# A change to a kernel

A Trainium2 kernel in raw Bass. Each change is traced through the code before it is run; then its result is given, and at the end why.

## The inputs

From the reference program:

~~~python
kernel_name = 'mk_seq_postln_d2_jaxref_r4_d88a14'
~~~

The reference program's inputs, by name, type and shape:

~~~text
L0_attn_x: float32 [4, 2048, 256]
L0_attn_Wq: float32 [256, 256]
L0_attn_bq: float32 [256]
L0_attn_Wk: float32 [256, 256]
L0_attn_bk: float32 [256]
L0_attn_Wv: float32 [256, 256]
L0_attn_bv: float32 [256]
L0_attn_Wo: float32 [256, 256]
L0_attn_bo: float32 [256]
L0_attn_orf: float32 [64, 16]
L0_ffn_w_gate: float32 [704, 256]
L0_ffn_w_up: float32 [704, 256]
L0_ffn_w_down: float32 [256, 704]
L1_attn_wq: float32 [256, 256]
L1_attn_wk_a: float32 [64, 256]
L1_attn_wk_b: float32 [256, 64]
L1_attn_wv_a: float32 [64, 256]
L1_attn_wv_b: float32 [256, 64]
L1_attn_wo: float32 [256, 256]
L1_ffn_w_router: float32 [256, 8]
L1_ffn_wi: float32 [8, 256, 1024]
L1_ffn_wo: float32 [8, 1024, 256]
~~~

## The kernel

This version passes the check below. Parts that the changes do not touch are left out, as marked.

~~~python
from contextlib import ExitStack
import numpy as np
import concourse.bass as bass
from concourse import mybir
F32 = mybir.dt.float32
BF16 = mybir.dt.bfloat16
I32 = mybir.dt.int32
U32 = mybir.dt.uint32
ALU = mybir.AluOpType
ACT = mybir.ActivationFunctionType
AX = mybir.AxisListType.X
P = 128
NT = 64
D = 256
CH = 16
EPS_LN = 1e-5
# ... lines 17 to 22 left out
class Queue:
    def __init__(self, sem):
        self.sem, self.items = sem, []
    def do(self, fn):
        d = Done(self.sem)
        self.items.append((fn, d))
        return d
    def wait(self, *dones):
        for d in dones:
            if d is not None:
                d.needed = True
                self.items.append((None, d))
    def number(self):
        n = 0
        for fn, d in self.items:
            if fn is not None and d.needed and d.sem is self.sem:
                n += 1
                d.value = n
    def emit(self, eng):
        seen = {}
        for fn, d in self.items:
            if fn is None:
# ... lines 45 to 47 left out
            else:
                ins = fn(eng)
                if d.sem is not self.sem:
                    ins.then_inc(d.sem, 16)
                elif d.needed:
                    ins.then_inc(d.sem, 1)
class Dmas:
    def __init__(self, queue, sems):
        self.queue, self.sems, self.n, self.last = queue, sems, 0, [None] * len(sems)
    def start(self, fn):
# ... lines 58 to 60 left out
        if self.last[i] is not None:
# ... lines 62 to 64 left out
        self.queue.items.append((fn, d))
# ... lines 66 to 72 left out
def program(nc, t, ctx):
    def sb(name, shape, dt=F32):
        return ctx.enter_context(nc.sbuf_tensor(name, shape, dt))
    def sem(name):
        return ctx.enter_context(nc.semaphore(name))
    def dram(name, shape, dt=F32):
        return nc.dram_tensor(name, shape, dt, kind="Internal").ap()
    PE, AC, VE, PO, SP = (Queue(sem(n)) for n in ("s_pe", "s_act", "s_dve", "s_pool", "s_sp"))
    dma = Dmas(SP, [sem(f"s_d{i}") for i in range(24)])
# ... lines 82 to 97 stand in the diff
        w = (w + 7) // 8 * 8
        v = arena[:, top[0]:top[0] + w]
        top[0] += w
        assert top[0] <= ARENA, top[0]
        if dt != F32:
            v = v.bitcast(dt)
        v = v[:, 0:n]
        if len(shape) == 3:
            v = v.rearrange("p (a b) -> p a b", a=shape[1])
        elif len(shape) == 4:
            v = v.rearrange("p (a b c) -> p a b c", a=shape[1], b=shape[2])
        elif len(shape) == 5:
            v = v.rearrange("p (a b c d) -> p a b c d", a=shape[1], b=shape[2], c=shape[3])
        return v
    def load(dst, src):
        return dma.start(lambda e: e.dma_start(dst, src))
    def copy(q, dst, src):
        if q is AC:
            return AC.do(lambda e: e.activation(dst, src, ACT.Copy))
        return q.do(lambda e: e.tensor_copy(dst, src))
    def mm(out, a, b, start=True, stop=True, skip=False):
        return PE.do(lambda e: e.matmul(out, a, b, start=start, stop=stop, skip_group_check=skip))
    def tr(out, a, n=P):
        return PE.do(lambda e: e.transpose(out, a, ident[0:n, 0:n]))
    def tt(q, out, a, b, op):
        return q.do(lambda e: e.tensor_tensor(out, a, b, op))
    def ts(q, out, a, s1, s2, op0, op1=None):
        if op1 is None:
            return q.do(lambda e: e.tensor_scalar(out, a, s1, None, op0))
        return q.do(lambda e: e.tensor_scalar(out, a, s1, s2, op0, op1))
    def stt(out, a, s, b, op0, op1):
        return VE.do(lambda e: e.scalar_tensor_tensor(out=out, in0=a, scalar=s, in1=b, op0=op0, op1=op1))
    def red(out, a, op, **k):
        return VE.do(lambda e: e.tensor_reduce(out, a, AX, op, **k))
    def act(out, a, f, bias=0.0, scale=1.0):
        return AC.do(lambda e: e.activation(out, a, f, bias=bias, scale=scale))
    ready = {}
# ... lines 135 to 146 stand in the diff
        for j in range(4):
# ... lines 148 to 163 stand in the diff
    def quant(x, n, sc, rs, xn, c, done, split=True, out=None):
        b = n // 16
        blk = lambda v: v.rearrange("p (b k) -> p b k", k=16)
        wide = lambda v: v.unsqueeze(2).to_broadcast([P, b, 16])
        VE.wait(*done)
        d = red(rs, blk(x), ALU.max, apply_absolute_value=True)
        VE.wait(d)
        d = ts(VE, sc, rs, 1.0 / 6.0, 1e-12, ALU.mult, ALU.max)
        VE.wait(d)
        d = VE.do(lambda e: e.reciprocal(rs, sc))
        VE.wait(d)
        d = ts(VE, rs, rs, 1.0 - 2.0 ** -24, None, ALU.mult)
        VE.wait(d)
        d = tt(VE, blk(xn), blk(x), wide(rs), ALU.mult)
        VE.wait(d)
        d = ts(VE, c.bitcast(I32), xn.bitcast(I32), 0x7F800000, None, ALU.bitwise_and)
        VE.wait(d)
        d = ts(VE, c, c, 1.0, MAGIC, ALU.max, ALU.mult)
        q = PO if split else VE
        q.wait(d)
        d = tt(q, xn, xn, c, ALU.add)
        q.wait(d)
        d = tt(q, xn, xn, c, ALU.subtract)
        VE.wait(d)
        out = xn if out is None else out
        return tt(VE, blk(out), blk(xn), wide(sc), ALU.mult)
# ... lines 190 to 192 left out
    mark0 = top[0]
# ... lines 194 to 198 left out
    zero = VE.do(lambda e: e.memset(W[:, :], 0.0))
    for name, dst in (("wg", wgT), ("wu", wuT), ("wd", wdT)):
        SP.wait(zero if name == "wg" else q)
        if name == "wd":
            d = [load(W[:, 0:1408].rearrange("p (a b) -> p a b", a=2), t["wd"].rearrange("(a p) b -> p a b", p=P))]
        else:
            d = [load(W[:, 0:1280].rearrange("p (a b) -> p a b", a=5), t[name][0:640, :].rearrange("(a p) b -> p a b", p=P)),
                 load(W[0:64, 1280:1536], t[name][640:704, :])]
        q = quant(W[:, :], 1536, wsc, wrs, wxn, wc, d + ([last_tr] if last_tr else []), split=False)
        PE.wait(q, ready["ident"])
        for a in range(6):
# ... lines 210 to 213 left out
            for kt in range(2):
                o = bk[0:n, kt * P:(kt + 1) * P] if name == "wd" else bk[:, kt * P:kt * P + n]
                src = wxn[:, kt * 704 + a * P:kt * 704 + a * P + n] if name == "wd" else wxn[0:n, a * 256 + kt * P:a * 256 + (kt + 1) * P]
                last_tr = PE.do(lambda e, o=o, src=src, k=(P if name == "wd" else n): e.transpose(o, src, ident[0:k, 0:k]))
            AC.wait(last_tr)
            if name == "wd":
                evs.append(copy(AC, dst[0:n, a, :], bk[0:n, 0:256]))
            else:
                evs.append(copy(AC, dst[:, :, a * P:a * P + n], bk[:, 0:256].rearrange("p (k n) -> p k n", k=2)[:, :, 0:n]))
    ready["w4"] = evs[-1]
    bfree = [[evs[-2]], [evs[-1]]] + [[] for _ in range(6)]
    top[0] = mark0
    SP.wait(last_tr)
    PO.wait(last_tr)
# ... lines 228 to 230 left out
    wl = {n: load(WT[n].rearrange("p a b -> p (a b)"), t[f"W{n}T"]) for n in "kvqo"}
    bqk = {n: take([P, 2]) for n in "qk"}
    bl = {n: load(bqk[n], t["b" + n]) for n in "qk"}
# ... lines 234 to 238 left out
    SP.wait(z)
# ... lines 240 to 254 left out
    aT = [take([P, 2, 512]) for _ in range(2)]
    xl = []
    for C in range(CH):
        xl.append(load(X[:, 4 * C:4 * C + 4, :], t["x"][512 * C:512 * C + 512, :].rearrange("(a p) d -> p a d", p=P)))
    xo = []
    for C in range(CH):
        PO.wait(xl[C], bl["o"])
# ... lines 262 to 270 left out
    def fetch(C):
        i = nx[0] % 3
        nx[0] += 1
        SP.wait(*xT_free[i])
        return i, load(xT[i].rearrange("p a b -> p (a b)"), t["xT"][C, :, :])
    def project(w, xi, xd):
        i = nq[0] % 2
        nq[0] += 1
        PE.wait(wl[w], xd)
        e = []
        for ht in range(2):
            PE.wait(*bfree[ht])
# ... lines 283 to 287 left out
        PO.wait(*e, *q2_free[i])
# ... lines 289 to 295 left out
    final0 = []
    for n, (kind, C) in enumerate(order):
        if n + 2 < len(order):
            pass
        xi, xd = pend.pop(0)
        c = C % 4
        if kind == "k":
# ... lines 303 to 314 left out
            def kv(j, f, pd):
                PE.wait(pd, ev[j])
# ... lines 317 to 324 left out
            for j in range(4):
                bb = 2 + 2 * (j % 2)
                PE.wait(*e, s, wb, nl, *bfree[bb])
                for ht in range(2):
                    mm(bank(bb + ht), qT[i][:, ht, j * P:(j + 1) * P], Wblk, True, False)
                    d = mm(bank(bb + ht), q2[i][:, ht, j * P:(j + 1) * P], nblk, False, True)
# ... lines 331 to 336 left out
                PO.wait(a)
                a = ts(PO, phi[f], phi[f], 1e-6, 0.125, ALU.add, ALU.mult)
# ... lines 339 to 343 left out
            if c == 3:
                VE.wait(dk, kz, *kv_free)
                src = bank(7)[:, 0:264].rearrange("p (a b) -> p a b", a=8)
                copy(VE, kvV[0:64, :, 0:16], src[0:64, :, 0:16])
                copy(VE, kvV[64:128, :, 16:32], src[64:128, :, 16:32])
                copy(VE, kvD[0:64, :, 0:16], src[0:64, :, 32:33].to_broadcast([64, 8, 16]))
                kvd = copy(VE, kvD[64:128, :, 16:32], src[64:128, :, 32:33].to_broadcast([64, 8, 16]))
                bfree[7] = [kvd]
        else:
            i, e, s, last = project("q", xi, xd)
            xT_free[xi] = [last]
            for ht in range(2):
                ds = []
                PE.wait(*e, s, wb, nl)
                for j in range(4):
                    PE.wait(*bfree[2 + j])
                    r = slice(32 * j, 32 * j + 32)
                    mm(bank(2 + j), Wblk[r, P * j:P * j + P], qT[i][r, ht, :], True, False)
                for j in range(4):
                    r = slice(32 * j, 32 * j + 32)
                    ds.append(mm(bank(2 + j), nblk[r, P * j:P * j + P], q2[i][r, ht, :], False, True))
                pq = phq[ht]
                adds = []
                for g in range(2):
                    AC.wait(ds[2 * g + 1], *phq_free[ht])
                    a = act(pq[:, 2 * g:2 * g + 2, :].rearrange("p a b -> p (a b)"), bank(2 + 2 * g, 2), ACT.Exp)
                    bfree[2 + 2 * g] = bfree[3 + 2 * g] = [a]
                    PO.wait(a)
                    v = pq[:, 2 * g:2 * g + 2, :]
                    adds.append(ts(PO, v, v, 1e-6, 0.125, ALU.add, ALU.mult))
                PE.wait(*adds, kvd, *bfree[6], *bfree[7])
                for j in range(4):
                    r = slice(32 * j, 32 * j + 32)
                    mm(bank(7)[r, :], kvD[:, 4 * ht + j, :], pq[:, j, :])
                d1 = PE.items[-1][1]
                for j in range(4):
                    r = slice(32 * j, 32 * j + 32)
                    d = mm(bank(6)[r, :], kvV[:, 4 * ht + j, :], pq[:, j, :])
                phq_free[ht] = [d]
                VE.wait(d1, *rB_free)
                a = VE.do(lambda e: e.reciprocal(rB, bank(7)))
                bfree[7] = [a]
                VE.wait(a, d, *aT_free[C % 2])
                at = tt(VE, aT[C % 2][:, ht, :], bank(6), rB, ALU.mult)
# ... lines 388 to 391 left out
            wr = []
            for j in range(4):
                bb = j % 2
                PE.wait(at, wl["o"], *bfree[bb])
                for k in range(2):
                    d = mm(bank(bb)[:, 0:256], aT[C % 2][:, k, j * P:(j + 1) * P], WT["o"][:, k, :], k == 0, k == 1)
                T = 4 * C + j
                VE.wait(d, xo[C])
# ... lines 400 to 407 stand in the diff
    s0 = [PE.items[-1][1], final0[-1][-1], kvd]
    NB = 3
    xq = [take([P, 256]) for _ in range(NB)]
    xc = [take([P, 256]) for _ in range(NB)]
    xs = [[take([P, 16]) for _ in range(2)] for _ in range(NB)]
    xqT = [take([P, 2, P]) for _ in range(2)]
    sg = [take([P, 704]) for _ in range(2)]
    hh = [take([P, 704]) for _ in range(NB)]
    hn = [take([P, 704]) for _ in range(NB)]
    hc = [take([P, 704]) for _ in range(NB)]
    hs = [[take([P, 44]) for _ in range(2)] for _ in range(NB)]
    hT = [take([P, 6, P]) for _ in range(2)]
    for q in (AC, VE, PO, PE):
        q.wait(*s0)
    xq_free, hn_free = [[] for _ in range(NB)], [[] for _ in range(NB)]
# ... lines 423 to 425 left out
    def quant_x(T):
        i = T % NB
        return quant(X[:, T, :], 256, xs[i][0], xs[i][1], xq[i], xc[i], final0[T // 4] + xq_free[i])
    def up(T, xd):
        i, b = T % NB, T % 2
        PE.wait(xd, *bfree[6])
        for k in range(2):
            d = tr(bank(6)[:, k * P:(k + 1) * P], xq[i][:, k * P:(k + 1) * P])
        xq_free[i] = [d]
        AC.wait(d, *xqT_free[b])
        a = copy(AC, xqT[b], bank(6)[:, 0:256].rearrange("p (a b) -> p a b", a=2))
        bfree[6] = [a]
        PE.wait(a, ready["w4"])
        for w, b0 in ((wgT, 0), (wuT, 2)):
            PE.wait(*bfree[b0], *bfree[b0 + 1])
            for k in range(2):
                for n in range(2):
                    d = mm(bank(b0 + n)[:, 0:352], xqT[b][:, k, :], w[:, k, n * 352:(n + 1) * 352], k == 0, k == 1)
# ... lines 444 to 451 left out
        h = tt(VE, hh[i].rearrange("p (a b) -> p a b", a=2), v, sg[b].rearrange("p (a b) -> p a b", a=2), ALU.mult)
        bfree[2] = bfree[3] = [h]
# ... lines 454 to 458 left out
    def down(T, qd):
        i, b = T % NB, T % 2
        PE.wait(qd, *bfree[4], *bfree[5])
        for g in range(2):
            for k in range(3):
                kk = 3 * g + k
                n = 64 if kk == 5 else P
                d = PE.do(lambda e, g=g, k=k, kk=kk, n=n: e.transpose(bank(4 + g)[0:n, k * P:(k + 1) * P],
                                                                     hn[i][:, kk * P:kk * P + n], ident[:, :]))
            if g == 0:
                AC.wait(d, *hT_free[b])
                a = copy(AC, hT[b][:, 0:3, :].rearrange("p a b -> p (a b)"), bank(4)[:, 0:384])
                bfree[4] = [a]
            else:
                AC.wait(d)
                a1 = copy(AC, hT[b][:, 3:5, :].rearrange("p a b -> p (a b)"), bank(5)[:, 0:256])
                a2 = copy(AC, hT[b][0:64, 5, :], bank(5)[0:64, 256:384])
                bfree[5] = [a2]
        hn_free[i] = [d]
        PE.wait(a, a1, a2, *bfree[7])
        for k in range(6):
            n = 64 if k == 5 else P
            d = mm(bank(7)[:, 0:256], hT[b][0:n, k, :], wdT[0:n, k, :], k == 0, k == 5)
        hT_free[b] = [d]
        VE.wait(d)
        w = tt(VE, X[:, T, :], bank(7)[:, 0:256], X[:, T, :], ALU.add)
# ... lines 485 to 490 stand in the diff
        if T + 2 < NT:
            xds[T + 2] = quant_x(T + 2)
        if T < NT:
            hds[T] = up(T, xds[T])
        if 0 <= T - 1 < NT:
            qds[T - 1] = quant_h(T - 1, hds[T - 1])
        if 0 <= T - 2:
# ... lines 498 to 520 stand in the diff
    mrow = take([P, 2, P], BF16)
# ... lines 522 to 543 stand in the diff
            d = mm(bank(0)[:, 256 * k + P * o:256 * k + P * o + P], wq1[:, o, k * P:(k + 1) * P], rot[:, o, :])
    for o in range(2):
        dk_ = mm(bank(1)[0:64, P * o:P * o + P], wkb[:, o, :], rot[:, o, :])
    AC.wait(d)
# ... lines 548 to 653 stand in the diff
        AC.wait(d, *mrow_free)
        a = copy(AC, mrow[0:64, 0, :], bank(bb)[0:64, 0:P])
        VE.wait(a)
        r = tt(VE, mres[0:64, :], bank(bb)[0:64, 0:P], mrow[0:64, 0, :], ALU.subtract)
        bfree[bb] = [r]
        VE.wait(r)
# ... lines 660 to 686 stand in the diff
            if u == 0:
                PE.wait(*rows, ones_d)
            PE.wait(*bfree[b0])
            for i in range(2):
                s = slots[2 * hp + i]
                d = mm(bank(b0 + i), KS[0:98, s, kt * P:(kt + 1) * P], QS[0:98, s, qc * 512:(qc + 1) * 512])
            f = nu[0] % 4
            nu[0] += 1
            AC.wait(d, *PBF[f])
            a = act(Pb[f], bank(b0, 2), ACT.Exp, scale=0.25)
# ... lines 697 to 709 stand in the diff
                fb, ab = exps.pop(u)
                PE.wait(aa, ab, vd)
                if kt == 0:
# ... lines 713 to 793 stand in the diff
    gk = take([P, 2, 64])
    mk = take([P, 2, 64, 8])
    M = take([P, 16, 2, 32], BF16)
    tot = take([P, 1024])
    inc = take([P, 1024])
    pos = take([P, 1024])
    slotf = take([P, 2, 64])
    sloti = take([P, 2, 64], U32)
    zt = take([P, 5120])
# ... lines 803 to 830 stand in the diff
    AC.wait(c1)
    c1 = act(pr, L, ACT.Exp)
    VE.wait(c1)
    c1 = red(m1, pr, ALU.add)
    VE.wait(c1)
    c1 = VE.do(lambda e: e.reciprocal(m1, m1))
    VE.wait(c1)
    c1 = tt(VE, pr, pr, bc8(m1), ALU.mult)
    for k in range(2):
        VE.wait(c1)
        c1 = red(gk[:, k, :], pr, ALU.max)
        VE.wait(c1)
        c1 = tt(VE, tmp, pr, bc8(gk[:, k, :]), ALU.is_equal)
        VE.wait(c1)
        c1 = stt(tmp.rearrange("p a b -> p (a b)"), tmp.rearrange("p a b -> p (a b)"), -8.0,
                 iot[:, 0, :, :].rearrange("p a b -> p (a b)"), ALU.mult, ALU.add)
        VE.wait(c1)
        c1 = red(m1, tmp, ALU.min)
        VE.wait(c1)
        c1 = tt(VE, mk[:, k, :, :], tmp, bc8(m1), ALU.is_equal)
        VE.wait(c1)
        for g in range(2):
            cM = copy(VE, M[:, 8 * g:8 * g + 8, k, :].rearrange("p e t -> p t e"), mk[:, k, 32 * g:32 * g + 32, :])
        if k == 0:
            c1 = stt(pr.rearrange("p a b -> p (a b)"), mk[:, k, :, :].rearrange("p a b -> p (a b)"), -2.0,
                     pr.rearrange("p a b -> p (a b)"), ALU.mult, ALU.add)
    PE.wait(cM, tb)
    Mf = M.rearrange("p a b c -> p (a b c)")
    for i in range(2):
        mm(bank(4 + i), trib[:, P:2 * P], Mf[:, 512 * i:512 * i + 512])
    for i in range(2):
        d = mm(bank(6 + i), trib[:, 0:P], Mf[:, 512 * i:512 * i + 512])
    VE.wait(d)
    c1 = copy(VE, tot, bank(4, 2))
    VE.wait(c1)
    c1 = VE.do(lambda e: e.tensor_tensor_scan(out=inc, data0=seg, data1=tot, initial=0.0, op0=ALU.mult, op1=ALU.add))
    VE.wait(c1)
    c1 = tt(VE, inc, inc, tot, ALU.subtract)
    VE.wait(c1)
    c1 = tt(VE, pos, bank(6, 2), inc, ALU.add)
    VE.wait(c1)
    c1 = ts(VE, inc, pos, float(CAP), 1e5, ALU.is_ge, ALU.mult)
    VE.wait(c1)
    c1 = tt(VE, pos, pos, inc, ALU.add)
    pos5 = pos.rearrange("p (a k c) -> p a k c", a=16, k=2)
    for k in range(2):
        VE.wait(c1)
        for g in range(2):
            c1 = tt(VE, tmp[:, 32 * g:32 * g + 32, :], pos5[:, 8 * g:8 * g + 8, k, :].rearrange("p e t -> p t e"),
                    iot[:, 1, 32 * g:32 * g + 32, :], ALU.add)
        VE.wait(c1)
        c1 = tt(VE, tmp, tmp, mk[:, k, :, :], ALU.mult)
        VE.wait(c1)
# ... lines 884 to 890 stand in the diff
            disp.append(pdma.start(lambda e, T=T, k=k: e.indirect_dma_start(
                out=xin[:, :], out_offset=bass.IndirectOffsetOnAxis(ap=sloti[:, k, T:T + 1], axis=0),
                in_=X[:, T, :], in_offset=None, bounds_check=SLOTS - 1, oob_is_err=False)))
    top[0] -= 5120
    wi = [take([P, 2, 1024]) for _ in range(2)]
    wo = [take([P, 8, 256]) for _ in range(2)]
    xr = [take([P, 3, 256]) for _ in range(2)]
    xrT = [take([P, 2, 320]) for _ in range(2)]
    h3 = [take([P, 8, 320]) for _ in range(2)]
    er = [take([P, 3, 256]) for _ in range(2)]
    yb = [take([P, 256]) for _ in range(8)]
    wfree, hfree, xrfree, xrTfree, erfree = [[], []], [[], []], [[], []], [[], []], [[], []]
    SP.wait(zl)
    SEGS = [(0, 128), (128, 128), (256, 64)]
    wloads = {}
    def wload(e_):
        i = e_ % 2
        SP.wait(*wfree[i])
        wloads[e_] = [load(wi[i].rearrange("p a b -> p (a b)"), t["wi"][e_, :, :]),
                      load(wo[i].rearrange("p a b -> p (a b)"), t["wo2"][e_, :, :])]
    wload(0)
    wload(1)
    SP.wait(*disp)
    eod = []
    bfree = [[] for _ in range(8)]
    for b_ in range(4, 8):
        bfree[b_] = [c1]
    for e_ in range(8):
        i = e_ % 2
        SP.wait(*xrfree[i])
        base = 320 * e_
        d1 = [load(xr[i][:, 0:2, :], xin[base:base + 256, :].rearrange("(a p) d -> p a d", p=P)),
              load(xr[i][0:64, 2, :], xin[base + 256:base + 320, :])]
        PE.wait(*d1)
        for k in range(2):
            PE.wait(*bfree[k])
            for s, (o, n) in enumerate(SEGS):
                d = tr(bank(k)[:, o:o + n], xr[i][0:n, s, k * P:(k + 1) * P], n)
            VE.wait(d, *xrTfree[i])
            a = copy(VE, xrT[i][:, k, :], bank(k)[:, 0:320])
# ... lines 931 to 934 left out
        for f in range(8):
            bb = 2 + f % 3
            PE.wait(*bfree[bb])
            for k in range(2):
                d = mm(bank(bb)[:, 0:320], wi[i][:, k, f * P:(f + 1) * P], xrT[i][:, k, :], k == 0, k == 1)
# ... lines 940 to 943 left out
            else:
                a = ts(VE, h3[i][:, f, :], bank(bb)[:, 0:320], 0.0, None, ALU.max)
            bfree[bb] = [a]
            ha.append(a)
        xrTfree[i] = [d]
        PE.wait(*ha)
        for s, (o, n) in enumerate(SEGS):
            bb = 5 + s
            PE.wait(*bfree[bb])
            for f in range(8):
                d = mm(bank(bb)[0:n, 0:256], h3[i][:, f, o:o + n], wo[i][:, f, :], f == 0, f == 7)
            AC.wait(d, *erfree[i])
            a = copy(AC, er[i][0:n, s, :], bank(bb)[0:n, 0:256])
# ... lines 957 to 959 left out
        SP.wait(a)
        erfree[i] = [load(eo[base:base + 256, :].rearrange("(a p) d -> p a d", p=P), er[i][:, 0:2, :]),
                     load(eo[base + 256:base + 320, :], er[i][0:64, 2, :])]
        eod += erfree[i]
        if e_ + 2 < 8:
            wload(e_ + 2)
    PO.wait(*eod)
    yfree = [[] for _ in range(8)]
# ... lines 968 to 974 stand in the diff
            n += 1
            PO.wait(*yfree[i])
            z = PO.do(lambda e, i=i: e.memset(yb[i], 0.0))
            PO.wait(z)
            gd = pdma.start(lambda e, T=T, k=k, i=i: e.indirect_dma_start(
                out=yb[i], out_offset=None, in_=eo[:, :],
                in_offset=bass.IndirectOffsetOnAxis(ap=sloti[:, k, T:T + 1], axis=0),
                bounds_check=SLOTS - 1, oob_is_err=False))
            VE.wait(gd)
            w = stt(X[:, T, :], yb[i], gk[:, k, T:T + 1], X[:, T, :], ALU.mult, ALU.add)
# ... lines 985 to 992 stand in the diff
    pdma.drain()
    for q in (PE, AC, VE, PO, SP):
        q.number()
    block = ctx.enter_context(nc.Block())
    @block.tensor
    def _(eng):
        PE.emit(eng)
    @block.scalar
    def _(eng):
        AC.emit(eng)
    @block.vector
    def _(eng):
        VE.emit(eng)
    @block.gpsimd
    def _(eng):
        PO.emit(eng)
    @block.sync
    def _(eng):
        SP.emit(eng)
def layout(inputs):
    f = lambda a: np.ascontiguousarray(np.asarray(a))
    x = np.asarray(inputs["L0_attn_x"]).reshape(8192, D)
    a = {"x": f(x), "xT": f(x.reshape(CH, 512, 2, P).transpose(0, 3, 2, 1).reshape(CH, P, 1024))}
    kt = lambda w, n: f(np.asarray(w).T.reshape(-1, P, n).transpose(1, 0, 2).reshape(P, -1))
    for n in "qkvo":
        a[f"W{n}T"] = kt(inputs[f"L0_attn_W{n}"], D)
    for n in "qk":
        a[f"b{n}"] = f(np.asarray(inputs[f"L0_attn_b{n}"]).reshape(2, P).T)
    for n in "vo":
        a[f"b{n}"] = f(np.broadcast_to(np.asarray(inputs[f"L0_attn_b{n}"]).reshape(1, D), (P, D)))
# ... lines 1023 to 1026 left out
    a["wq1"] = f(np.asarray(inputs["L1_attn_wq"]).reshape(2, P, D).transpose(1, 0, 2).reshape(P, -1))
    a["wkvaT"] = kt(np.concatenate([np.asarray(inputs["L1_attn_wk_a"]), np.asarray(inputs["L1_attn_wv_a"])], 0), P)
    a["wkb"] = f(np.asarray(inputs["L1_attn_wk_b"]).reshape(2, P, 64).transpose(1, 0, 2).reshape(P, -1))
    a["wvbT"] = f(np.asarray(inputs["L1_attn_wv_b"]).T)
    a["wo1T"] = kt(inputs["L1_attn_wo"], D)
    a["wr"] = f(np.asarray(inputs["L1_ffn_w_router"]).reshape(2, P, 8).transpose(1, 0, 2).reshape(P, 16))
    a["wi"] = f(np.asarray(inputs["L1_ffn_wi"]).reshape(8, 2, P, 1024).transpose(0, 2, 1, 3).reshape(8, P, 2048))
    a["wo2"] = f(np.asarray(inputs["L1_ffn_wo"]).reshape(8, 8, P, D).transpose(0, 2, 1, 3).reshape(8, P, 2048))
# ... lines 1035 to 1050 left out
    a["rot"] = f(r.transpose(1, 0, 2).reshape(P, 256))
# ... lines 1052 to 1056 left out
    a["sel"] = s
    tri = np.zeros((P, 256), np.float32)
    tri[:, 0:128] = np.triu(np.ones((P, P)), 1)
    tri[:, 128:] = 1.0
    a["tri"] = tri
# ... lines 1062 to 1079 left out
~~~

## The check

Each version is built for the chip and then run in the instruction-level simulator with its race detector on. The run must end, and the outputs must be finite and agree with the reference within bounds. A version can fail by a data race, a semaphore race, a deadlock, NaN or inf, wrong values, a read of memory that it has not written, or a refusal by the build. The simulator fills memory that was never written with NaN and refuses most reads of bytes that still belong to an earlier tile. The race detector takes semaphore waits and drains, with what follows from them, as order. Queue order serves between TensorE's matmuls and transposes, except in the row-tile case below; on another engine it does not order a compute instruction's write after an earlier compute instruction's read, whatever the distance. It also counts as data races, when nothing orders them, two engines on one PSUM bank and 32-partition quadrant, reads included; two matmuls from different row tiles of one tiling mode into one bank and quadrant; and two Pool instructions in which different Q7 cores both read or both write the same 16 partitions, the cores being counted from each operand's start partition. A wait on an engine's compute instruction covers its earlier compute instructions. Most reads of SBUF or PSUM bytes last written under another tensor's name are refused, padding included.

## Change 1, to the kernel above

~~~diff
--- before.py
+++ after.py
@@ -82,16 +82,17 @@
     pdma = Dmas(PO, [sem(f"s_g{i}") for i in range(16)])
     ps = ctx.enter_context(nc.psum_tensor("ps", [P, 4096], F32))
     bank = lambda i, n=1: ps[:, 512 * i:512 * (i + n)]
-    X = sb("X", [P, NT, D])
     ident = sb("identity", [P, P])
     stat = sb("stat", [P, 8, 4, 6])
     mv = sb("mv", [P, 8, 4, 2])
     vpe = sb("vpe", [P, 8, 4])
     rstd = sb("rstd", [P, 8, 4])
     nhalf = sb("nhalf", [P, 4])
-    ARENA = 36200
+    ARENA = 52200
     arena = sb("arena", [P, ARENA])
-    top = [0]
+    X = arena[:, 0:NT * D].rearrange("p (a b) -> p a b", a=NT)
+    L = sb("L", [P, 64, 8])[:, :, :]
+    top = [NT * D]
     def take(shape, dt=F32):
         n = int(np.prod(shape[1:]))
         w = n if dt in (F32, I32, U32) else (n + 1) // 2
@@ -135,12 +136,12 @@
     ready["ident"] = load(ident[:, :], t["ident"])
     ready["nhalf"] = PO.do(lambda e: e.memset(nhalf[:, :], -0.5))
     ln_n = [0]
-    def norm_stats(T0, written):
+    def norm_stats(v, written):
         i = ln_n[0] % 8
         ln_n[0] += 1
         VE.wait(*written)
         for j in range(4):
-            src = X[:, T0 + j, :]
+            src = v[:, j, :]
             dst = stat[:, i, j, :]
             s = VE.do(lambda e, src=src, dst=dst: e.bn_stats(dst, src))
         VE.wait(s)
@@ -148,16 +149,16 @@
             dst, src = mv[:, i, j, :], stat[:, i, j, :]
             a = VE.do(lambda e, src=src, dst=dst: e.bn_aggr(dst, src))
         PO.wait(a, ready["nhalf"])
-        v = ts(PO, vpe[:, i, :], mv[:, i, :, 1], EPS_LN, None, ALU.add)
-        PO.wait(v)
+        vp = ts(PO, vpe[:, i, :], mv[:, i, :, 1], EPS_LN, None, ALU.add)
+        PO.wait(vp)
         r = tt(PO, rstd[:, i, :], vpe[:, i, :], nhalf[:, :], ALU.pow)
         return i, r
-    def norm_apply(T0, i, r, q=None, outs=None):
+    def norm_apply(v, i, r, q=None):
         q = q or VE
         q.wait(r)
         d = []
         for j in range(4):
-            dst = X[:, T0 + j, :]
+            dst = v[:, j, :]
             m, s = mv[:, i, j, 0:1], rstd[:, i, j:j + 1]
             d.append(q.do(lambda e, dst=dst, m=m, s=s: e.tensor_scalar(dst, dst, m, s, ALU.subtract, ALU.mult)))
         return d
@@ -400,8 +401,8 @@
                 wr.append(tt(VE, X[:, T, :], bank(bb)[:, 0:256], X[:, T, :], ALU.add))
                 bfree[bb] = [wr[-1]]
             aT_free[C % 2] = [d]
-            ii, r = norm_stats(4 * C, wr)
-            final0.append(norm_apply(4 * C, ii, r))
+            xv = X[:, 4 * C:4 * C + 4, :]
+            final0.append(norm_apply(xv, *norm_stats(xv, wr)))
         if n + 2 < len(order):
             pend.append(fetch(order[n + 2][1]))
     top[0] = mark0
@@ -485,6 +486,8 @@
         bfree[7] = [w]
         return w
     final1 = []
+    stored1 = []
+    x1d = dram("x1d", (8192, D))
     xds = {0: quant_x(0), 1: quant_x(1)}
     hds, qds, wrs_ = {}, {}, {}
     for T in range(NT + 2):
@@ -498,23 +501,29 @@
             wrs_[T - 2] = down(T - 2, qds[T - 2])
             if (T - 2) % 4 == 3:
                 T0 = T - 5
-                ii, r = norm_stats(T0, [wrs_[T0 + k] for k in range(4)])
-                final1.append(norm_apply(T0, ii, r))
+                xv = X[:, T0:T0 + 4, :]
+                f = norm_apply(xv, *norm_stats(xv, [wrs_[T0 + k] for k in range(4)]))
+                SP.wait(*f)
+                stored1.append(load(x1d[P * T0:P * T0 + 512, :].rearrange("(a p) d -> p a d", p=P), xv))
+                final1.append(f)
     top[0] = 0
     s1 = [PE.items[-1][1], final1[-1][-1], bfree[5][0], bfree[0][0]]
-    for q in (AC, VE, PO, PE, SP):
+    for q in (AC, VE, PO, PE):
         q.wait(*s1)
-    qp = dram("qp", (4, 3, 2, P, 2048), BF16)
-    kp = dram("kp", (4, 3, 2, P, 2048), BF16)
+    SP.wait(*s1, *stored1)
+    x2d = dram("x2d", (8192, D))
+    qd = dram("qd", (4, 6, 256, 2048), BF16)
+    kd = dram("kd", (4, 6, 256, 2048), BF16)
     wqR = take([P, 2, 256])
     wkaT = take([P, 2, P])
     wkR = take([P, 256])
     wvb = take([P, 256])
     wo1 = take([P, 2, 256])
+    wr8 = take([P, 2, 8])
     sel = take([P, 68])
     QS = take([P, 8, 2048], BF16)
     KS = take([P, 8, 2048], BF16)
-    VA = take([P, 16, 16, 32])
+    VA = [take([P, 16, 16, 32]) for _ in range(2)]
     Pb = [take([P, 1024]) for _ in range(4)]
     mx4 = take([P, 64, 4])
     mxr = take([P, 64])
@@ -522,22 +531,23 @@
     mres = take([P, P])
     Ob = take([P, 512])
     den = take([P, 16])
-    mark2 = top[0]
     at2 = take([P, 16, 256])
-    top[0] = mark2
+    xc2 = take([P, 4, 256])
     x2T = take([P, 2, 512])
     lat = take([P, 512])
     parts = take([P, 3, 2, 512], BF16)
     pres = take([P, 2, 512])
-    top[0] = mark2 + 4096
+    eb = take([P, 4, 256])
     aT2 = take([P, 2, P])
-    rot = arena[:, mark2:mark2 + 256].rearrange("p (a b) -> p a b", a=2)
-    wq1 = arena[:, mark2 + 256:mark2 + 768].rearrange("p (a b) -> p a b", a=2)
-    wkb = arena[:, mark2 + 768:mark2 + 896].rearrange("p (a b) -> p a b", a=2)
-    l1 = [load(rot.rearrange("p a b -> p (a b)"), t["rot"]), load(wq1.rearrange("p a b -> p (a b)"), t["wq1"]),
-          load(wkb.rearrange("p a b -> p (a b)"), t["wkb"])]
+    rT2 = take([P, 2, P])
+    rot = eb[:, 0, :].rearrange("p (a b) -> p a b", a=2)
+    wq1 = eb[:, 1:3, :]
+    wkb = eb[:, 3, 0:128].rearrange("p (a b) -> p a b", a=2)
+    l1 = [load(eb[:, 0, :], t["rot"]), load(wq1.rearrange("p a b -> p (a b)"), t["wq1"]),
+          load(eb[:, 3, 0:128], t["wkb"])]
     l2 = [load(wkaT.rearrange("p a b -> p (a b)"), t["wkvaT"]), load(wvb[64:128, :], t["wvbT"]),
-          load(wo1.rearrange("p a b -> p (a b)"), t["wo1T"]), load(sel, t["sel"])]
+          load(wo1.rearrange("p a b -> p (a b)"), t["wo1T"]), load(sel, t["sel"]),
+          load(wr8.rearrange("p a b -> p (a b)"), t["wr"])]
     PE.wait(*l1)
     for k in range(2):
         for o in range(2):
@@ -548,106 +558,122 @@
     wq_d = copy(AC, wqR.rearrange("p a b -> p (a b)"), bank(0))
     AC.wait(dk_)
     wk_d = copy(AC, wkR[0:64, :], bank(1)[0:64, 0:256])
-    setup2 = [wq_d, wk_d]
     bfree = [[wq_d], [wk_d]] + [[] for _ in range(6)]
-    VE.do(lambda e: e.memset(VA, 1.0))
+    for v in VA:
+        VE.do(lambda e, v=v: e.memset(v, 1.0))
     ones_d = VE.do(lambda e: e.memset(KS[96:98, :, :], 1.0))
     PBF = [[] for _ in range(4)]
     slot_free = [[] for _ in range(8)]
-    final2 = []
-    at_free = []
-    VA_free = []
-    mrow_free = []
-    Ob_free = []
+    final2, stored2 = [], []
+    VA_free = [[ones_d], [ones_d]]
+    mrow_free, Ob_free, at2_free = [], [], []
     nu = [0]
-    def prep(b):
-        nonlocal VA_free
-        st = []
-        x2_free, lat_free, parts_free, pres_free = list(at_free) + setup2, [], [], []
+    pf = {"xc": [], "x2": [], "lat": [], "parts": [], "pres": [], "eb": [dk_, d], "aT": [], "rT": []}
+    prepared = {}
+    def prep(b, bks):
+        st, n = [], 0
+        def nb():
+            nonlocal n
+            n += 1
+            bb = bks[n % len(bks)]
+            PE.wait(*bfree[bb])
+            return bb
         for c in range(4):
             C = 4 * b + c
-            PE.wait(*final1[C])
+            SP.wait(*pf["xc"])
+            xd = load(xc2, x1d[512 * C:512 * C + 512, :].rearrange("(a p) d -> p a d", p=P))
+            yield
+            PE.wait(xd)
             for k in range(2):
-                PE.wait(*bfree[k])
+                bb = nb()
                 for j in range(4):
-                    d = tr(bank(k)[:, j * P:(j + 1) * P], X[:, 4 * C + j, k * P:(k + 1) * P])
-                AC.wait(d, *x2_free)
-                e = copy(AC, x2T[:, k, :], bank(k))
-                bfree[k] = [e]
-            PE.wait(e, *l2, *bfree[2])
+                    d = tr(bank(bb)[:, j * P:(j + 1) * P], xc2[:, j, k * P:(k + 1) * P])
+                AC.wait(d, *pf["x2"])
+                e = copy(AC, x2T[:, k, :], bank(bb))
+                bfree[bb] = [e]
+                yield
+            pf["xc"] = [d]
+            PE.wait(e, *l2)
+            bb = nb()
             for k in range(2):
-                d = mm(bank(2), wkaT[:, k, :], x2T[:, k, :], k == 0, k == 1)
-            AC.wait(d, *lat_free)
-            la = copy(AC, lat, bank(2))
-            bfree[2] = [la]
-            for w, dr in (("q", qp), ("k", kp)):
+                d = mm(bank(bb), wkaT[:, k, :], x2T[:, k, :], k == 0, k == 1)
+            AC.wait(d, *pf["lat"])
+            la = copy(AC, lat, bank(bb))
+            bfree[bb] = [la]
+            yield
+            for w, dr in (("q", qd), ("k", kd)):
+                rs = []
                 for ht in range(2):
-                    bb = 3 + ht
-                    PE.wait(setup2[0], setup2[1], *bfree[bb])
+                    PE.wait(wq_d, wk_d)
+                    bb = nb()
                     if w == "q":
                         for k in range(2):
                             d = mm(bank(bb), wqR[:, k, ht * P:(ht + 1) * P], x2T[:, k, :], k == 0, k == 1)
-                        x2_free = [d]
+                        pf["x2"] = [d]
                     else:
                         PE.wait(la)
                         d = mm(bank(bb), wkR[0:64, ht * P:(ht + 1) * P], lat[0:64, :])
-                    AC.wait(d, *parts_free)
+                    AC.wait(d, *pf["parts"])
                     a = copy(AC, parts[:, 0, ht, :], bank(bb))
-                    VE.wait(a, *pres_free)
+                    VE.wait(a, *pf["pres"])
                     r = tt(VE, pres[:, ht, :], bank(bb), parts[:, 0, ht, :], ALU.subtract)
                     bfree[bb] = [r]
-                    PO.wait(r)
+                    rs.append(r)
+                    yield
+                for ht in range(2):
+                    PO.wait(rs[ht])
                     m = copy(PO, parts[:, 1, ht, :], pres[:, ht, :])
                     PO.wait(m)
                     l = tt(PO, parts[:, 2, ht, :], pres[:, ht, :], parts[:, 1, ht, :], ALU.subtract)
-                pres_free = [l]
+                pf["pres"] = [l]
                 SP.wait(l, a)
-                parts_free = []
-                for i in range(3):
-                    for ht in range(2):
-                        parts_free.append(load(dr[b, i, ht, :, 512 * c:512 * c + 512], parts[:, i, ht, :]))
-                st += parts_free
+                pf["parts"] = []
+                for n_, i in enumerate((0, 1, 2, 0, 1, 0) if w == "q" else (0, 0, 0, 1, 1, 2)):
+                    dst = dr[b, n_, :, 512 * c:512 * c + 512].rearrange("(a p) t -> p a t", p=P)
+                    pf["parts"].append(load(dst, parts[:, i, :, :]))
+                st += pf["parts"]
+                yield
             for j in range(4):
-                PE.wait(la, *bfree[5])
-                d = mm(bank(5)[:, 0:256], lat[64:128, j * P:(j + 1) * P], wvb[64:128, :])
-                VE.wait(d, *VA_free)
-                v = copy(VE, VA[:, 4 * c + j, :, 0:16], bank(5)[:, 0:256].rearrange("p (a b) -> p a b", a=16))
-                bfree[5] = [v]
-            lat_free = [d]
-        return st, v, d
+                PE.wait(la)
+                bb = nb()
+                d = mm(bank(bb)[:, 0:256], lat[64:128, j * P:(j + 1) * P], wvb[64:128, :])
+                VE.wait(d, *VA_free[b % 2])
+                v = copy(VE, VA[b % 2][:, 4 * c + j, :, 0:16], bank(bb)[:, 0:256].rearrange("p (a b) -> p a b", a=16))
+                bfree[bb] = [v]
+                if j % 2:
+                    yield
+            pf["lat"] = [d]
+        prepared[b] = (st, v)
     def fetch_heads(b, g, st):
         ld = []
         SP.wait(*st)
-        for hh_ in range(4):
-            h = 4 * g + hh_
+        for i in range(4):
+            h = 4 * g + i
             s = h % 8
-            ht, r = h // 8, 16 * (h % 8)
             SP.wait(*slot_free[s])
-            one = []
-            for n, (a, k) in enumerate(zip((0, 1, 2, 0, 1, 0), (0, 0, 0, 1, 1, 2))):
-                one.append(load(QS[16 * n:16 * n + 16, s, :], qp[b, a, ht, r:r + 16, :]))
-                one.append(load(KS[16 * n:16 * n + 16, s, :], kp[b, k, ht, r:r + 16, :]))
-            ld.append(one)
+            ld.append([load(QS[0:96, s, :], qd[b, :, 16 * h:16 * h + 16, :]),
+                       load(KS[0:96, s, :], kd[b, :, 16 * h:16 * h + 16, :])])
         return ld
     def max_units(b, g, ld, bks):
         nonlocal mrow_free
         n = 0
-        for hh_ in range(4):
-            s = (4 * g + hh_) % 8
+        for i in range(4):
+            s = (4 * g + i) % 8
             for qt in range(16):
                 for kc in range(4):
                     bb = bks[n % len(bks)]
                     if qt == 0 and kc == 0:
-                        PE.wait(*ld[hh_])
+                        PE.wait(*ld[i])
                     PE.wait(*bfree[bb])
                     d = mm(bank(bb), QS[0:96, s, qt * P:(qt + 1) * P], KS[0:96, s, kc * 512:(kc + 1) * 512])
                     VE.wait(d)
-                    r = red(mx4[:, hh_ * 16 + qt, kc:kc + 1], bank(bb), ALU.max)
+                    r = red(mx4[:, i * 16 + qt, kc:kc + 1], bank(bb), ALU.max)
                     bfree[bb] = [r]
                     n += 1
                     yield None
         VE.wait(r)
         r = red(mxr, mx4, ALU.max, negate=True)
+        yield None
         bb = bks[0]
         PE.wait(r, *bfree[bb])
         d = tr(bank(bb)[0:64, 0:P], mxr)
@@ -660,27 +686,85 @@
         m = copy(VE, mrow[0:64, 1, :], mres[0:64, :])
         SP.wait(m)
         out = []
-        for hh_ in range(4):
-            s = (4 * g + hh_) % 8
-            for i in range(2):
-                out.append(load(QS[96 + i:97 + i, s, :], mrow[16 * hh_:16 * hh_ + 16, i, :]))
+        for i in range(4):
+            s = (4 * g + i) % 8
+            for k in range(2):
+                out.append(load(QS[96 + k:97 + k, s, :], mrow[16 * i:16 * i + 16, k, :]))
         mrow_free = list(out)
         yield out
-    def drive(gen, k):
-        r = None
-        for _ in range(k):
-            if gen is None:
-                return None
-            r = next(gen)
-            if r is not None:
-                return r
-        return r
-    def attend(b, g, rows, vd, gen):
+    def finish(b, w):
+        nonlocal at2_free
+        for q4 in range(4):
+            T0 = 16 * b + 4 * q4
+            SP.wait(*pf["eb"])
+            ed = load(eb, x1d[P * T0:P * T0 + 512, :].rearrange("(a p) d -> p a d", p=P))
+            wr = []
+            for j in range(4):
+                T = 4 * q4 + j
+                PE.wait(w, *bfree[5])
+                for k in range(2):
+                    d = tr(bank(5)[:, k * P:(k + 1) * P], at2[:, T, k * P:(k + 1) * P])
+                AC.wait(d, *pf["aT"])
+                a = copy(AC, aT2.rearrange("p a b -> p (a b)"), bank(5)[:, 0:256])
+                bfree[5] = [a]
+                at2_free = [d]
+                yield
+                PE.wait(a, *bfree[5])
+                for k in range(2):
+                    d = mm(bank(5)[:, 0:256], aT2[:, k, :], wo1[:, k, :], k == 0, k == 1)
+                pf["aT"] = [d]
+                VE.wait(d, ed)
+                wr.append(tt(VE, eb[:, j, :], bank(5)[:, 0:256], eb[:, j, :], ALU.add))
+                bfree[5] = [wr[-1]]
+                yield
+            st = norm_stats(eb, wr)
+            yield
+            yield
+            f = norm_apply(eb, *st)
+            final2.append(f)
+            SP.wait(*f)
+            sd = load(x2d[P * T0:P * T0 + 512, :].rearrange("(a p) d -> p a d", p=P), eb)
+            stored2.append(sd)
+            yield
+            for j in range(4):
+                PE.wait(*f, *bfree[5])
+                for k in range(2):
+                    d = tr(bank(5)[:, k * P:(k + 1) * P], eb[:, j, k * P:(k + 1) * P])
+                AC.wait(d, *pf["rT"])
+                a = copy(AC, rT2.rearrange("p a b -> p (a b)"), bank(5)[:, 0:256])
+                bfree[5] = [a]
+                yield
+                PE.wait(a, *bfree[5])
+                for k in range(2):
+                    dd = mm(bank(5)[:, 0:8], rT2[:, k, :], wr8[:, k, :], k == 0, k == 1)
+                pf["rT"] = [dd]
+                VE.wait(dd)
+                c = copy(VE, L[:, T0 + j, :], bank(5)[:, 0:8])
+                bfree[5] = [c]
+                yield
+            pf["eb"] = [sd, d]
+        ready["L"] = c
+    bg = []
+    def background():
+        while bg:
+            try:
+                next(bg[0])
+                return
+            except StopIteration:
+                bg.pop(0)
+    def attend(b, g, rows, gen):
         nonlocal Ob_free
         slots = [(4 * g + i) % 8 for i in range(4)]
+        vd = prepared[b][1]
         got = None
         units = [(qc, kt, hp) for qc in range(4) for kt in range(16) for hp in range(2)]
         exps = {}
+        tail = []
+        def more(k=1):
+            nonlocal got
+            for _ in range(k):
+                if gen is not None and got is None:
+                    got = next(gen)
         def scores(u):
             qc, kt, hp = units[u]
             b0 = 2 * (nu[0] % 2)
@@ -697,13 +781,36 @@
             bfree[b0] = bfree[b0 + 1] = [a]
             exps[u] = (f, a)
             return d
+        def close(qc):
+            nonlocal Ob_free
+            VE.wait(bfree4[0], *Ob_free)
+            o = copy(VE, Ob, bank(4))
+            bfree[4] = [o]
+            yield
+            PE.wait(o, *l2, *bfree[5])
+            for i in range(4):
+                d = mm(bank(5)[:, 68 * i:68 * i + 68], Ob[:, i * P:(i + 1) * P], sel)
+            Ob_free = [d]
+            v = bank(5)[:, 0:272].rearrange("p (a b) -> p a b", a=4)
+            VE.wait(d)
+            r = VE.do(lambda e: e.reciprocal(den.rearrange("p (a b) -> p a b", a=4), v[:, :, 64:68]))
+            VE.wait(r, *at2_free)
+            for i in range(4):
+                w = tt(VE, at2[:, 4 * qc + i, 64 * g:64 * g + 64].rearrange("p (a b) -> p a b", a=4),
+                       v[:, i, 0:64].rearrange("p (a b) -> p a b", a=4),
+                       den[:, 4 * i:4 * i + 4].unsqueeze(2).to_broadcast([P, 4, 16]), ALU.mult)
+            bfree[5] = [w]
+            done.append(w)
+        bfree4 = [None]
+        done = []
+        closing = None
         sc_last = scores(0)
         sc_last = scores(1)
         for u in range(128):
+            more(1)
             if u + 2 < 128:
                 sc_last = scores(u + 2)
-            if got is None:
-                got = drive(gen, 2)
+            more(1)
             qc, kt, hp = units[u]
             if hp == 1:
                 fa, aa = exps.pop(u - 1)
@@ -713,81 +820,67 @@
                     PE.wait(*bfree[4])
                 for i in range(4):
                     src = Pb[(fa, fb)[i // 2]][:, 512 * (i % 2):512 * (i % 2) + 512]
-                    d = mm(bank(4)[32 * i:32 * i + 32, :], VA[:, kt, 4 * g + i, :], src, kt == 0, kt == 15)
+                    d = mm(bank(4)[32 * i:32 * i + 32, :], VA[b % 2][:, kt, 4 * g + i, :], src, kt == 0, kt == 15)
                 PBF[fa] = [d]
                 PBF[fb] = [d]
                 if kt == 15:
-                    VE.wait(d, *Ob_free)
-                    o = copy(VE, Ob, bank(4))
-                    bfree[4] = [o]
-                    PE.wait(o, *l2, *bfree[5])
-                    for i in range(4):
-                        d = mm(bank(5)[:, 68 * i:68 * i + 68], Ob[:, i * P:(i + 1) * P], sel)
-                    Ob_free = [d]
-                    v = bank(5)[:, 0:272].rearrange("p (a b) -> p a b", a=4)
-                    VE.wait(d)
-                    r = VE.do(lambda e: e.reciprocal(den.rearrange("p (a b) -> p a b", a=4), v[:, :, 64:68]))
-                    VE.wait(r)
-                    for i in range(4):
-                        w = tt(VE, at2[:, 4 * qc + i, 64 * g:64 * g + 64].rearrange("p (a b) -> p a b", a=4),
-                               v[:, i, 0:64].rearrange("p (a b) -> p a b", a=4),
-                               den[:, 4 * i:4 * i + 4].unsqueeze(2).to_broadcast([P, 4, 16]), ALU.mult)
-                    bfree[5] = [w]
+                    bfree4[0] = d
+                    closing = close(qc)
+                    next(closing)
+                elif closing is not None:
+                    for _ in closing:
+                        pass
+                    closing = None
+                if u % 8 == 7:
+                    more(2)
+            elif u % 8 in (2, 6) or (u % 4 == 0 and g < 3):
+                background()
+        for _ in closing:
+            pass
         for s in slots:
             slot_free[s] = [sc_last]
+        VA_free[b % 2] = [d]
         while gen is not None and got is None:
-            got = drive(gen, 1)
-        return got, w, d
-    aT2_free = []
-    for b in range(4):
-        st, vd, pd = prep(b)
-        lds = {0: fetch_heads(b, 0, st), 1: fetch_heads(b, 1, [])}
-        gen = max_units(b, 0, lds[0], [6, 7])
-        rows = None
-        while rows is None:
-            rows = drive(gen, 1)
-        VE.wait(*st)
-        for g in range(4):
-            gen = max_units(b, g + 1, lds[g + 1], [6, 7]) if g < 3 else None
-            rows, w, d = attend(b, g, rows, vd, gen)
-            if g + 2 < 4:
-                lds[g + 2] = fetch_heads(b, g + 2, [])
-        VA_free = [d, *PBF[0]]
-        wr = []
-        for T in range(16):
-            bb = T % 2
-            PE.wait(w, *bfree[bb])
-            for k in range(2):
-                d = tr(bank(bb)[:, k * P:(k + 1) * P], at2[:, T, k * P:(k + 1) * P])
-            AC.wait(d, *aT2_free)
-            a = copy(AC, aT2.rearrange("p a b -> p (a b)"), bank(bb)[:, 0:256])
-            bfree[bb] = [a]
-            PE.wait(a, *bfree[2 + bb])
-            for k in range(2):
-                d = mm(bank(2 + bb)[:, 0:256], aT2[:, k, :], wo1[:, k, :], k == 0, k == 1)
-            aT2_free = [d]
-            VE.wait(d)
-            xx = X[:, 16 * b + T, :]
-            wr.append(tt(VE, xx, bank(2 + bb)[:, 0:256], xx, ALU.add))
-            bfree[2 + bb] = [wr[-1]]
-            if T % 4 == 3:
-                T0 = 16 * b + T - 3
-                ii, r = norm_stats(T0, wr[-4:])
-                final2.append(norm_apply(T0, ii, r))
-        at_free = [d]
+            got = next(gen)
+        return got, done[-1]
+    for _ in prep(0, [0, 1, 2, 3, 5]):
+        pass
+    lds = {(0, 0): fetch_heads(0, 0, prepared[0][0]), (0, 1): fetch_heads(0, 1, [])}
+    gen = max_units(0, 0, lds[0, 0], [6, 7])
+    rows = None
+    while rows is None:
+        rows = next(gen)
+    groups = [(b, g) for b in range(4) for g in range(4)]
+    for n, (b, g) in enumerate(groups):
+        gen = None
+        if g == 0 and b < 3:
+            bg.append(prep(b + 1, [5]))
+        if n + 1 < 16:
+            gen = max_units(*groups[n + 1], lds[groups[n + 1]], [6, 7])
+        rows, w = attend(b, g, rows, gen)
+        if n + 2 < 16:
+            nb_, ng = groups[n + 2]
+            if ng == 0:
+                while bg:
+                    background()
+            lds[nb_, ng] = fetch_heads(nb_, ng, prepared[nb_][0])
+        if g == 3:
+            bg.append(finish(b, w))
+    while bg:
+        background()
     top[0] = 0
-    s2 = [PE.items[-1][1], final2[-1][-1], AC.items[-1][1]]
+    s2 = [PE.items[-1][1], final2[-1][-1], AC.items[-1][1], ready["L"]]
     for q in (AC, VE, PO, PE, SP):
         q.wait(*s2)
+    SP.wait(*stored2)
+    X = take([P, NT, D])
+    xld = [load(X[:, 4 * c:4 * c + 4, :], x2d[512 * c:512 * c + 512, :].rearrange("(a p) d -> p a d", p=P)) for c in range(CH)]
     xin = dram("xin", (SLOTS, D))
     eo = dram("eo", (SLOTS, D))
-    wr8 = take([P, 2, 8])
     tri = take([P, 256])
     trib = take([P, 256], BF16)
     seg = take([P, 1024])
     iot = take([P, 3, 64, 8])
-    x3T = [take([P, 2, P]) for _ in range(2)]
-    L = take([P, 64, 8])
     pr = take([P, 64, 8])
     tmp = take([P, 64, 8])
     m1 = take([P, 64])
@@ -803,28 +896,12 @@
     zd = VE.do(lambda e: e.memset(zt, 0.0))
     SP.wait(zd)
     zl = load(xin.rearrange("(p a) d -> p (a d)", p=P), zt)
-    lr = [load(wr8.rearrange("p a b -> p (a b)"), t["wr"]), load(tri, t["tri"]), load(seg, t["seg"]),
+    lr = [load(tri, t["tri"]), load(seg, t["seg"]),
           load(iot.rearrange("p a b c -> p (a b c)"), t["iot"])]
     VE.wait(*lr)
     tb = copy(VE, trib, tri)
     bfree = [[] for _ in range(8)]
-    x3f = [[], []]
-    for T in range(NT):
-        bb = T % 2
-        PE.wait(*final2[T // 4], *bfree[bb])
-        for k in range(2):
-            d = tr(bank(bb)[:, k * P:(k + 1) * P], X[:, T, k * P:(k + 1) * P])
-        AC.wait(d, *x3f[bb])
-        a = copy(AC, x3T[bb].rearrange("p a b -> p (a b)"), bank(bb)[:, 0:256])
-        bfree[bb] = [a]
-        PE.wait(a, *lr)
-        for k in range(2):
-            d = mm(bank(2)[:, 8 * T:8 * T + 8], x3T[bb][:, k, :], wr8[:, k, :], k == 0, k == 1)
-        x3f[bb] = [d]
     bc8 = lambda v: v.unsqueeze(2).to_broadcast([P, 64, 8])
-    VE.wait(d)
-    c1 = copy(VE, L, bank(2).rearrange("p (a b) -> p a b", a=64))
-    VE.wait(c1)
     c1 = red(m1, L, ALU.max)
     VE.wait(c1)
     c1 = tt(VE, L, L, bc8(m1), ALU.subtract)
@@ -884,7 +961,7 @@
         c1 = red(slotf[:, k, :], tmp, ALU.add)
     VE.wait(c1)
     c1 = copy(VE, sloti, slotf)
-    PO.wait(c1, zl)
+    PO.wait(c1, zl, *xld)
     disp = []
     for T in range(NT):
         for k in range(2):
@@ -968,7 +1045,7 @@
     n = 0
     wr = []
     outs = []
-    VE.wait(*disp)
+    VE.wait(*disp, *xld)
     for T in range(NT):
         for k in range(2):
             i = n % 8
@@ -985,8 +1062,8 @@
             yfree[i] = [w]
             VE.wait(w)
         if T % 4 == 3:
-            ii, r = norm_stats(T - 3, [w])
-            f = norm_apply(T - 3, ii, r)
+            xv = X[:, T - 3:T + 1, :]
+            f = norm_apply(xv, *norm_stats(xv, [w]))
             SP.wait(*f)
             outs.append(load(t["out"][P * (T - 3):P * (T + 1), :].rearrange("(a p) d -> p a d", p=P), X[:, T - 3:T + 1, :]))
     dma.drain()
~~~

### Trace

1. The hunks, in order.
- Allocation: `X` becomes `arena[:, 0:NT * D]`, ARENA grows from 36200 to 52200, `L` gets its own tensor, and `top` starts at 16384.
- `norm_stats` and `norm_apply` take views instead of a tile index.
- The norm after layer-0 attention uses `xv`.
- The layer-0 FFN stores each normalised group of four tiles to `x1d` and records it in `stored1`.
- Phase change: `top[0] = 0`. AC, VE, PO and PE wait on `s1`; only SP also waits on `stored1`. New names include `x2d`, `qd`, `kd`, `xc2`, `eb` and `rT2`; `wr8` moves here and `VA` is double.
- `prep` becomes a generator, heads load with one DMA per side, and `finish`, `background` and `close` are new. Banks in `attend` are 0-3 for scores, 4 for output, 5 for `close` and background work and 6/7 for maxima.
- MoE: `X` is retaken at 0 and loaded from `x2d`; the router block is removed; waits on `xld` are added.

2. Space. Printed tensors per partition: arena 52200 x 4 = 208800 bytes, ident 512, `stat` 768, `mv` 256, `vpe` 128, `rstd` 128, `nhalf` 16, `L` 2048. The sum is 212656, against about 212,800. It fits, with about 150 bytes left. The earlier printed sum was 65536 + 144800 + 1808 = 212144, so growth is 512 bytes.

3. Arena offsets in the attention phase, in words. wqR 0, wkaT 512, wkR 768, wvb 1024, wo1 1280, wr8 1792, sel 1808 (68 rounds to 72), QS 1880, KS 10072, VA[0] 18264, VA[1] 26456, Pb 34648. After Pb the remaining takes are 256, 64, 128, 128, 512, 16, 4096, 1024, 1024, 512, 1536, 1024, 1024, 256 and 256, which end at 50600, under 52200. In the MoE phase the persistent takes reach 25408 and the expert buffers add 19712, giving 45120. Both assertions close.

4. Who still uses words 0 to 16383 when the attention phase begins? X tile T lies at 256T to 256T+255. The new line `stored1.append(load(x1d[...], xv))` makes a DMA read four tiles over all 128 partitions. The last, T0 = 60, reads words 15360 to 16383. It is issued after `SP.wait(*f)`, so it comes after the last `norm_apply`, and nothing in `s1` comes after it: `s1` holds the last PE instruction, `final1[-1][-1]`, `bfree[5][0]` and `bfree[0][0]`.

5. Does the first AC write into wqR meet those reads? `wq_d` writes words 0 to 511, tiles 0 and 1. It waits on the PE matmul, PE waits on `*l1`, and SP issued `l1` only after `SP.wait(*s1, *stored1)`. The order reaches AC through the loads, and that place closes. `wk_d` waits on `dk_` behind the same PE wait and closes too.

6. Does the VE write into VA meet them? `VE.do(lambda e, v=v: e.memset(v, 1.0))` starts at word 18264, above 16383. It has no overlap with X. Earlier users of that range include FFN and layer-0 attention buffers, covered by `s1` as far as engines go.

7. Does the next VE write meet them? `ones_d = VE.do(lambda e: e.memset(KS[96:98, :, :], 1.0))` covers words 10072 to 18263 on partitions 96 and 97. Words 10072 to 16383 are part of X tile 39 and all of tiles 40 to 63. The last seven store DMAs, T0 = 36 to 60, read bytes in that range, partitions 96 and 97 included.
What stands before it on VE is `q.wait(*s1)`, then the two VA memsets, which carry no wait. For T0 = 60 the chain is norm_apply, then SP wait, then store; VE waits only on norm_apply. No VE wait leads back from the completion of any store, as the wait on `stored1` sits on SP alone. The two long memsets give time, not an order; the check counts only semaphore waits and drains with what follows from them. The Trainium skill's DMA page says completion is known from the completion semaphore, and none is waited on here.
So a DMA read and a VE write of the same SBUF bytes are unordered. Before the change X was a separate tensor and no store read it at this point.

8. Could slot reuse inside `Dmas.start` order the last store before VE? Its waits are on the issuing queue; the printed `Dmas(SP, ...)` names SP. SP's waits do not bind VE unless VE waits, directly or through another engine's wait, on something SP issues afterwards, and before `ones_d` VE does not. The suspicion stands.

9. Remaining places, briefly. `at2` reuse: `finish(b)` reads tile T while `attend(b+1, 0)` overwrites groups. Background steps run on every even u when g < 3, 64 per attend. `finish` has 8+2+1+8 = 19 yields per quarter. Tile 15's transpose is emitted in step 57+7 = 64, at u = 126, before `close(3)` at u = 127. `VE.wait(r, *at2_free)` then covers it, so this closes exactly.

10. `max_units` emits 256 scoring yields, one more after the reduction, then `out`, 258 in all. `attend` offers 256 plus 32 steps and then a while loop, so rows arrive. `while bg: background()` at g = 2 guarantees that `prep(b+1)` is finished before `prepared[nb_]` is read. No cycle shows.

11. `L` is written by every `finish` under its own name, and `s2` holds `ready["L"]` before `red(m1, L, ...)`. The reload of X is waited on by PO and VE before use. The reload into words 0 to 16383 is issued after `s2` and `stored2`. These close.

12. Weighing. The printed operands give no build refusal, and no deadlock was found. The race of step 7 has no ordering edge on any schedule, since it follows from the missing VE wait and the overlap of KS with X. It should be reported when `ones_d` is reached, before any output exists. Left-out lines belong to earlier phases and cannot add a VE wait between the last store and `ones_d`. The forecast is a data race between the `x1d` stores reading X and the VE memset of `KS[96:98]`.

Verdict before the run: it fails with a data race (chance of passing: 5 in 100).

### Result

The version failed with a data race.

~~~text
RaceCondition: Single-core race (core 0)
WRITE(arena) without proper synchronization with prior op READ(arena) that updates s_d8 to 64, but this WRITE only waited on s_d8 >= 48. The prior op is SDMA packets on HWDGE queue of SP (qSPDynamicHW) engines 0,1,2,3,4,5,6,7,8,9,10,11,12,13,14,15 (#80 on engine 0).
Prior Instruction I-47697 :  SP DMACopy wait:S[s_d8]>=48 out=[dt.float32@x1d_set+1179648:[[256, 128], [32768, 4], [1, 256]]] in=[dt.float32@arena_set+9216:[[52200, 128], [256, 4], [1, 256]]] queue=qSPDynamicHW mode=Copy oob_is_err=True cce_op=AluOpType.bypass single_packet=False ant_dge_precooked=True  update:S[s_d8]+=16
Current Instruction I-34095 : DVE Memset out=[dt.bfloat16@arena_set+10042544:[[104400, 2], [1, 16384]]] mode=Const constant=16256  update:S[s_dve]++1
~~~

## Trying a fix

Step 7 found this. The current instruction I-34095 is the `KS[96:98]` memset, starting at word 10072. The prior I-47697, the T0 = 36 store from word 9216, raises `s_d8` to 64; VE has waited only for 48. VE needs the `stored1` completions at the phase change.

~~~diff
--- before.py
+++ after.py
@@ -509,7 +509,6 @@
     top[0] = 0
     s1 = [PE.items[-1][1], final1[-1][-1], bfree[5][0], bfree[0][0]]
-    for q in (AC, VE, PO, PE):
-        q.wait(*s1)
-    SP.wait(*s1, *stored1)
+    for q in (AC, VE, PO, PE, SP):
+        q.wait(*s1, *stored1)
     x2d = dram("x2d", (8192, D))
     qd = dram("qd", (4, 6, 256, 2048), BF16)
~~~

All sixteen stores must complete before any queue enters the attention phase, so the memset is ordered after every read of X. The stores stand earlier on SP and need only earlier work, so the waits close no cycle; space is unchanged. `stored2` needs no such wait: `eb` starts at word 49064 and the MoE buffers end at 45120. The remaining risk is a second fault, hidden so far, in the new attention generators. Chance of passing: 84 in 100.

The patched version passed the check.

The run confirms that the fault is gone and that it hid no second one that this check reports; the patched version was not run on a chip. The patch cures the fault and keeps the change. It orders a little more than the fault needs: VE's two `VA` memsets touch none of X's words yet now wait for all sixteen stores, and `ones_d` needs only the seven from T0 = 36 to 60. The waits on AC, PO and PE add no order that their first attention work lacked.

## Why change 1 failed

The deciding rule, from the check, is that only semaphore waits and drains, with what follows from them, order a DMA read before a later write on an engine. A wait on `norm_apply` shows that the data is ready to store, not that the store has read it.

In the passing kernel before the change `X` was its own tensor and had no `x1d` stores, so the same memset touched none of its bytes.

A chip is exposed too: the Trainium skill's DMA page makes the full completion count the author's ordering. If the memset came first, its bf16 ones, taken in pairs as fp32 words, would enter `x1d` from partitions 96 and 97; this was not run on a chip.

The trace in hindsight. Step 7 decided it, with the right range, partitions and missing VE wait; the reported store is the first of its seven. Step 12 is false in "Left-out lines belong to earlier phases": lines inside `Dmas.start` and `Queue.emit` serve every phase, and others stand in the expert loop. Step 8 rested partly on the unprinted part of `Dmas.start`; the message settles that doubt for the T0 = 36 store. The sums of steps 2 and 3 and the yield counts of steps 9 and 10 recount as written. The patched version, which differs only in these waits, bears out the closed doubts on space, `at2` reuse and the generators for this check.

To carry over. When a buffer moves into a reused arena and gains a store DMA at the end of its phase, check that every engine, and every queue other than the store's own, that writes those bytes in the next phase is ordered after the store's completion before its first such write, directly or through another wait. A wait on the queue that issues the DMAs serves another engine only if that engine waits, directly or through another engine's wait, for something the queue did afterwards.
